# A change to a kernel

A Trainium2 kernel in Tile. Each change is traced through the code before it is run; then its result is given, and at the end why.

## The inputs

From the reference program:

~~~python
kernel_name = 'mk_perceiver_d1_seqx_r2_5fee95'
~~~

The reference program's inputs, by name, type and shape:

~~~text
x: float32 [32, 64, 512]
ctx_1024: float32 [32, 1601, 512]
mask_BxS2_bk0: bool [32, 1601]
L0_xattn_rms_scale: float32 [512]
L0_xattn_q_w: float32 [4, 512, 128]
L0_xattn_kv_w: float32 [2, 1, 512, 128]
L0_xattn_out_w: float32 [4, 128, 512]
L0_attn_WQ: float32 [512, 512]
L0_attn_WK: float32 [512, 512]
L0_attn_WV: float32 [512, 512]
L0_attn_WO: float32 [512, 512]
L0_ffn_W_fc: float32 [2048, 512]
L0_ffn_ln_w: float32 [2048]
L0_ffn_ln_b: float32 [2048]
L0_ffn_W_proj: float32 [512, 2048]
~~~

## The kernel

This version passes the check below. Parts that the changes do not touch are left out, as marked.

~~~python
from contextlib import ExitStack
import numpy as np
import concourse.bass as bass
import concourse.tile as tile
from concourse import mybir
from concourse._compat import with_exitstack
from concourse.masks import make_identity
F32 = mybir.dt.float32
I32 = mybir.dt.int32
F32R = mybir.dt.float32r
U8 = mybir.dt.uint8
AF = mybir.ActivationFunctionType
ALU = mybir.AluOpType
AX = mybir.AxisListType
PSUM = bass.MemoryType.PSUM
P = 128
B, T, D = 32, 64, 512
S = 1601
NT = B * T // P
DC = D // P
NH, HD = 4, 128
MASK_FILL = -2.3819763e38
HEADS, DK = 16, 32
CAUSAL_FILL = -3.0e38
FF = 2048
GA = 2
GT = 4
FC = FF // P
NC = -(-S // P)
NQ = NH * T
SPANS = [(0, 3 * P), (3 * P, 3 * P), (6 * P, 3 * P), (9 * P, S - 9 * P)]
HALVES = [7] * 4 + [6] * 7 + [5] * 6 + [4] * 5 + [3] * 5 + [2] * 4 + [1]
def paired():
    order = []
    for odd in (1, 0):
        of = [r for r in range(B) if HALVES[r] % 2 == odd]
        half = len(of) // 2
        order += [(of[k], of[-1 - k]) for k in range(half)]
    kinds = [(HALVES[r], HALVES[q]) for r, q in order]
    turn = [(7, 1), (7, 3), (5, 3), (5, 5), (6, 4), (4, 4), (6, 2)]
    return [r for kind in turn for pair, k in zip(order, kinds) if k == kind for r in pair]
ORDER = paired()
CAP = [HALVES[r] for r in ORDER]
PAIRS = list(zip(CAP[::2], CAP[1::2]))
# ... lines 45 to 47 left out
TABLE = [WHOLE.index(PART.get(k, k)) for k in PAIRS]
SKIP = [(sum(PART.get(k, k)) - sum(k)) // 2 for k in PAIRS]
# ... lines 50 to 52 left out
def perceiver_kernel(ctx: ExitStack, tc: tile.TileContext, a: dict, out: bass.AP):
# ... lines 54 to 57 left out
    const = ctx.enter_context(tc.tile_pool(name="const", bufs=1))
    xpool = ctx.enter_context(tc.tile_pool(name="xres", bufs=1))
    small = ctx.enter_context(tc.tile_pool(name="small", bufs=4))
    norm = ctx.enter_context(tc.tile_pool(name="norm", bufs=2))
# ... lines 62 to 65 left out
    neghalf = const.tile([P, HEADS], F32, name="neghalf")
    nc.vector.memset(neghalf, -0.5)
    xs = [xpool.tile([P, D], F32, tag=f"x{t}", name=f"x{t}") for t in range(NT)]
    bank = const.tile([P, 4, FF], F32, name="bank")
    attention_weights = {
        k: bank[:, i].rearrange("p (c d) -> p c d", d=D) for i, k in enumerate(("WQ", "WK", "WV", "WO"))
    }
    qT_all = bank.rearrange("p c (s h t) -> p (c s) h t", h=NH, t=T)
    def centred(src, gain, eps, name):
        stats = small.tile([P, 6], F32, tag="stats", name=f"stats_{name}")
        nc.vector.bn_stats(stats, src)
        mv = small.tile([P, 2], F32, tag="mv", name=f"mv_{name}")
        nc.vector.bn_aggr(mv, stats)
        rs = small.tile([P, 1], F32, tag="rs", name=f"rs_{name}")
        nc.vector.tensor_scalar(rs, mv[:, 1:2], gain, eps, ALU.mult, ALU.add)
        nc.gpsimd.tensor_tensor(rs, rs, neghalf[:, 0:1], ALU.pow)
# ... lines 82 to 87 stand in the diff
    turned_probs = wo.rearrange("p h (k q) -> p (h k) q", q=P)
    ints = const.tile([1, B + 1], I32, name="ints")
    with ExitStack() as st:
        q1 = st.enter_context(tc.tile_pool(name="q1", bufs=1))
        q2 = st.enter_context(tc.tile_pool(name="q2", bufs=2))
        q4 = st.enter_context(tc.tile_pool(name="q4", bufs=4))
        qs_t = st.enter_context(tc.tile_pool(name="qs_t", bufs=2, space=PSUM))
        qs_q = st.enter_context(tc.tile_pool(name="qs_q", bufs=4, space=PSUM))
        qs_r = st.enter_context(tc.tile_pool(name="qs_r", bufs=1, space=PSUM))
        wq = q1.tile([P, DC, NH, HD], F32, name="wq")
        scale1 = q1.tile([P, DC], F32, name="scale1")
        qcos = q1.tile([P, T], F32, name="qcos")
        qsin = q1.tile([P, T], F32, name="qsin")
        m8 = q1.tile([P, B, NC], U8, name="m8")
# ... lines 102 to 104 left out
        def fetch(t):
            raws[t] = q4.tile([P, D], F32, tag="xraw", name=f"xraw_{t}")
# ... lines 107 to 126 left out
        nc.vector.tensor_scalar(scale1, scale1, 1.0, None, ALU.add)
        def query_input(g):
            xT = q2.tile([P, DC, 2 * P], F32, tag="xT", name=f"xT_{g}")
            for i in range(2):
                t = 2 * g + i
                xn = centred(raws.pop(t), 1.0 + 1e-6, 1e-11, f"q{t}")
                tp = qs_t.tile([P, DC, P], F32, tag="tp", name=f"tpq_{t}")
                for c in range(DC):
                    nc.tensor.transpose(tp[:, c, :], xn[:, c * P : (c + 1) * P], ident)
                nc.scalar.copy(xT[:, :, i * P : (i + 1) * P], tp)
                if t + 4 < NT:
                    fetch(t + 4)
            return xT
        def queries(g, xT):
            for h in range(NH):
                ps = qs_q.tile([P, 4, T], F32, tag="q", name=f"q_{g}_{h}")
                for c in range(DC):
                    nc.tensor.matmul(
                        ps.rearrange("p b t -> p (b t)"),
                        wq[:, c, h, :],
                        xT[:, c, :],
# ... lines 148 to 150 left out
                t = q2.tile([P, 4, T], F32, tag="rt", name=f"rtq_{g}_{h}")
                u = q2.tile([P, 4, T], F32, tag="ru", name=f"ruq_{g}_{h}")
                wide = lambda v: v.unsqueeze(1).to_broadcast([v.shape[0], 4, T])
                nc.vector.tensor_tensor(t[:H], ps[H:], wide(qsin[H:]), ALU.mult)
                nc.vector.tensor_tensor(t[H:], ps[:H], wide(qsin[:H]), ALU.mult)
                nc.vector.tensor_tensor(u, ps, wide(qcos), ALU.mult)
                nc.gpsimd.tensor_tensor(qT_all[:, 4 * g : 4 * g + 4, h, :], u, t, ALU.add)
        def ranks():
            mf = q1.tile([P, B, NC], F32, name="mf")
            nc.vector.tensor_copy(mf, m8)
            halves = q1.tile([B, B, 2, NC], F32, name="halves")
            for k in range(2):
# ... lines 163 to 171 left out
                nc.vector.scalar_tensor_tensor(
                    halves[:, :, k],
# ... lines 174 to 177 left out
                    ALU.mult,
                )
            need = q1.tile([B, B], F32, name="need")
            nc.vector.tensor_reduce(need, halves.rearrange("p b k c -> p b (k c)"), AX.X, ALU.max)
            key = q1.tile([B, B], F32, name="key")
            nc.vector.scalar_tensor_tensor(key, need, float(B), table[:, 0], ALU.mult, ALU.add)
            own = q1.tile([B, B], F32, name="own")
            nc.vector.tensor_tensor(own, key, table[:, 1], ALU.mult)
            mine = q1.tile([B, 1], F32, name="mine")
            nc.vector.tensor_reduce(mine, own, AX.X, ALU.add)
            above = q1.tile([B, B], F32, name="above")
            nc.vector.tensor_scalar(above, key, mine, None, ALU.is_gt)
            rank = q1.tile([B, 1], F32, name="rank")
            nc.vector.tensor_reduce(rank, above, AX.X, ALU.add)
# ... lines 192 to 203 left out
        xT = query_input(0)
        for c in range(DC):
            (nc.gpsimd if c % 2 else nc.vector).tensor_scalar(
                wq[:, c], wq[:, c], scale1[:, c : c + 1], None, ALU.mult
            )
        for g in range(B // 4):
            after = query_input(g + 1) if g + 1 < B // 4 else None
            queries(g, xT)
            if g == 0:
                ranks()
                for c in range(DC):
                    nc.gpsimd.tensor_scalar(
                        wkv[:, c], wkv[:, c], scale1[:, c : c + 1], None, ALU.mult
                    )
            xT = after
# ... lines 219 to 221 left out
    def sequence(i, engine=mybir.EngineType.SP):
        return nc.values_load(
            ints[:, i : i + 1],
            engines=[engine],
            min_val=0,
            max_val=B - 1,
            skip_runtime_bounds_check_because="a permutation of the sequences, made by ranking them",
        )
    def cross_last():
# ... lines 231 to 233 left out
        p1 = st.enter_context(tc.tile_pool(name="p1", bufs=1))
# ... lines 235 to 239 left out
        ps_pt = st.enter_context(tc.tile_pool(name="ps_pt", bufs=2, space=PSUM))
        ps_m = st.enter_context(tc.tile_pool(name="ps_m", bufs=2, space=PSUM))
# ... lines 242 to 247 left out
        def parts(p):
            n, m = PAIRS[p]
            return (0, n * T), (n * T, m * T)
        def load(p):
# ... lines 252 to 254 left out
            for j in range(tiles(p)):
                nats[p, j] = natp.tile([P, D], F32, tag="nat", name=f"nat_{p}_{j}")
            for s, (v, (at, n)) in enumerate(zip(vals, parts(p))):
                src = a["ctxT"][bass.ds(v, 1)].rearrange("b (c p) s -> p (b c) s", p=P)
                nc.sync.dma_start(ct[:, :, at : at + n], src[:, :, S - n :])
                done = 0
                while done < n:
                    j, row = divmod(at + done, P)
                    w = min(P - row, n - done)
                    src = mem[bass.ds(v, 1), S - n + done : S - n + done + w, :]
                    nc.sync.dma_start(
                        nats[p, j][row : row + w, :], src.rearrange("b s d -> (b s) d")
                    )
                    done += w
                nc.sync.dma_start(
                    m8[:, at : at + n], a["mask"][bass.ds(v, 1), S - n :].to_broadcast([P, n])
                )
                nc.sync.dma_start(
                    xs[p][s * T : (s + 1) * T, :], a["x"][bass.ds(v, 1)].rearrange("b t d -> (b t) d")
# ... lines 274 to 289 left out
        def square(p, j):
            if j == 0:
                mss[p] = small.tile([P, WIN], F32, tag="ms", name=f"ms_{p}")
            sq = p1.tile([P, D], F32, tag="sq", name=f"sq_{p}_{j}")
            nc.scalar.activation(
                sq, nats.pop((p, j)), AF.Square, accum_out=mss[p][:, j : j + 1]
            )
        def inverse_rms(p):
            n = tiles(p)
            r = small.tile([P, WIN], F32, tag="rstd", name=f"rstd_{p}")
            nc.vector.tensor_scalar(r[:, :n], mss.pop(p)[:, :n], 1.0 / D, 1e-6, ALU.mult, ALU.add)
            nc.gpsimd.tensor_tensor(r[:, :n], r[:, :n], neghalf[:, :n], ALU.pow)
            rstds[p] = r
            bias = p2.tile([P, N], F32, tag="bias", name=f"bias_{p}")
            nc.gpsimd.tensor_scalar(
                bias[:, : n * P], m8s.pop(p)[:, : n * P], -1.0, -MASK_FILL, ALU.add, ALU.mult
            )
            biases[p] = bias
        def project(p, j):
            if j == 0:
                kvs[p] = late3.tile([P, WIN, 2, HD], F32, tag="kv", name=f"kv_{p}")
            ps = ps_kv.tile([P, 2, HD], F32, tag="kv", name=f"kvp_{p}_{j}")
# ... lines 312 to 319 left out
            nc.scalar.activation(kvs[p][:, j], ps, AF.Copy, scale=rstds[p][:, j : j + 1])
        def rotate(p):
            n, at = tiles(p), SKIP[p]
            kn = kvs[p][:, :n, 0]
            co, si = (tabs[p][:, k, at : at + n] for k in range(2))
            t = p1.tile([P, WIN, HD], F32, tag="rt", name=f"rt_{p}")
            kr = p2.tile([P, WIN, HD], F32, tag="kr", name=f"kr_{p}")
            nc.gpsimd.tensor_tensor(kr[:, :n], kn, co, ALU.mult)
            nc.vector.tensor_tensor(t[:, :n, :H], kn[:, :, H:], si[:, :, H:], ALU.mult)
            nc.vector.tensor_tensor(t[:, :n, H:], kn[:, :, :H], si[:, :, :H], ALU.mult)
            nc.gpsimd.tensor_tensor(kr[:, :n], kr[:, :n], t[:, :n], ALU.add)
            krs[p] = kr
        def turn_keys(p):
            n, kr = tiles(p), krs.pop(p)
            kT = p2.tile([P, N], F32, tag="kT", name=f"kT_{p}")
            for j0 in range(0, n, 4):
                m = min(4, n - j0)
                tp = ps_m.tile([P, 4 * P], F32, tag="mm", name=f"kt_{p}_{j0}")
                for j in range(m):
                    nc.tensor.transpose(tp[:, j * P : (j + 1) * P], kr[:, j0 + j, :], ident)
                nc.vector.tensor_copy(kT[:, j0 * P : (j0 + m) * P], tp[:, : m * P])
            kTs[p] = kT
        def logits(p, s):
            if s == 0:
                probs[p] = late3.tile([P, 2, N], F32, tag="pr", name=f"pr_{p}")
                tops[p] = small.tile([P, 2, 2], F32, tag="top", name=f"top_{p}")
            at, n = parts(p)[s]
            cols = slice(at, at + n)
            for k in range(2):
                ps = ps_lg.tile([P, 512], F32, tag="lg", name=f"lgp_{p}_{s}_{k}")
# ... lines 350 to 356 left out
                nc.vector.tensor_tensor_reduce(
# ... lines 358 to 362 left out
                    ALU.add,
# ... lines 364 to 366 left out
            nc.vector.tensor_scalar(tops[p][:, s], tops[p][:, s], -1.0, None, ALU.mult)
        def exponentials(p, s):
            if s == 0:
                tots[p] = small.tile([P, 2, 2], F32, tag="tot", name=f"tot_{p}")
            at, n = parts(p)[s]
# ... lines 372 to 386 left out
        def turn_probs(p):
            n, pr = tiles(p), probs.pop(p)
            pT = late2.tile([P, WIN, NQ], F32, tag="pT", name=f"pT_{p}")
            for j in range(0, n, 2):
                m = min(2, n - j)
                tp = ps_pt.tile([P, 2, NQ], F32, tag="pt", name=f"pt_{p}_{j}")
                for l in range(m):
                    at = slice((j + l) * P, (j + l + 1) * P)
# ... lines 395 to 399 left out
        def attend(p, pT):
            kv = kvs.pop(p)
            encT = late2.tile([P, NH, 2, T], F32, tag="encT", name=f"encT_{p}")
            encs = [ps_m.tile([P, NQ], F32, tag="mm", name=f"enc_{p}_{s}") for s in range(2)]
            for s, (at, n) in enumerate(parts(p)):
                done = 0
# ... lines 406 to 421 left out
            o = ps_m.tile([P, D], F32, tag="mm", name=f"xo_{p}")
# ... lines 423 to 436 left out
        for p in range(NT + 2):
            now, last, old = p < NT, 0 < p <= NT, p > 1
            n = tiles(p) if now else 0
            ahead = tiles(p + 1) if p + 1 < NT else 0
# ... lines 441 to 485 left out
        cross_out(NT - 1)
        st.close()
    def cross_all():
# ... lines 489 to 495 left out
        p1 = st.enter_context(tc.tile_pool(name="p1", bufs=1))
        ps_kv = st.enter_context(tc.tile_pool(name="ps_kv", bufs=3, space=PSUM))
        ps_lg = st.enter_context(tc.tile_pool(name="ps_lg", bufs=2, space=PSUM))
        ps_m = st.enter_context(tc.tile_pool(name="ps_m", bufs=2, space=PSUM))
# ... lines 500 to 503 left out
        def load_wide(b, k):
            s0, w = SPANS[k]
            ct = ctp.tile([P, DC, SPANS[-1][1]], F32, tag="ct", name=f"ct_{b}_{k}")
            src = a["ctxT"][b].rearrange("(c p) s -> p c s", p=P)
            nc.sync.dma_start(ct[:, :, :w], src[:, :, s0 : s0 + w])
            cts[b, k] = ct
        def load_long(b, c0):
            ids = range(c0, min(NC, c0 + 2))
            nat = natp.tile([P, 2, D], F32, tag="nat", name=f"nat_{b}_{c0}")
            if rows(ids[-1]) == P:
                src = mem[b, c0 * P : (ids[-1] + 1) * P, :]
                nc.sync.dma_start(nat, src.rearrange("(c p) d -> p c d", p=P))
# ... lines 516 to 518 left out
        def squares(b, c0):
            if c0 == 0:
                msqs[b] = small.tile([P, NC], F32, tag="msq", name=f"msq_{b}")
                rstds[b] = small.tile([P, NC], F32, tag="rstd", name=f"rstd_{b}")
            nat = nats.pop((b, c0))
            for j, c in enumerate(range(c0, min(NC, c0 + 2))):
                n = rows(c)
                sq = p1.tile([P, D], F32, tag="sq", name=f"sq_{b}_{c}")
                nc.scalar.activation(
                    sq[:n], nat[:n, j, :], AF.Square, accum_out=msqs[b][:n, c : c + 1]
                )
        def inverse_rms(b, c0, c1):
            n = rows(c1 - 1) if c1 - c0 == 1 else P
            m, r = msqs[b][:n, c0:c1], rstds[b][:n, c0:c1]
            nc.vector.tensor_scalar(r, m, 1.0 / D, 1e-6, ALU.mult, ALU.add)
            nc.gpsimd.tensor_tensor(r, r, neghalf[:n, : c1 - c0], ALU.pow)
# ... lines 535 to 542 left out
        for t in range(NT):
            nc.scalar.dma_start(xs[t], x_in[t * P : (t + 1) * P, :])
# ... lines 545 to 547 left out
        nc.gpsimd.tensor_scalar(bias, m8, -1.0, -MASK_FILL, ALU.add, ALU.mult)
        def keys(b, k):
# ... lines 550 to 552 left out
            ps = ps_kv.tile([P, 512], F32, tag="kv", name=f"pk_{b}_{k}")
# ... lines 554 to 557 left out
            t = p2.tile([P, SPANS[-1][1]], F32, tag="rt", name=f"rt_{b}_{k}")
            u = p2.tile([P, SPANS[-1][1]], F32, tag="ru", name=f"ru_{b}_{k}")
            at = slice(s0, s0 + w)
            nc.vector.tensor_tensor(t[:H, :w], ps[H:, :w], ksin[H:, at], ALU.mult)
            nc.vector.tensor_tensor(t[H:, :w], ps[:H, :w], ksin[:H, at], ALU.mult)
            nc.vector.tensor_tensor(u[:, :w], ps[:, :w], kcos[:, at], ALU.mult)
            nc.gpsimd.tensor_tensor(kTs[b][:, at], u[:, :w], t[:, :w], ALU.add)
        def values(b, k):
# ... lines 566 to 568 left out
            ct = cts.pop((b, k))
            ps = ps_kv.tile([P, 512], F32, tag="kv", name=f"pv_{b}_{k}")
# ... lines 571 to 574 left out
            vT = p2.tile([P, SPANS[-1][1]], F32, tag="vT", name=f"vT_{b}_{k}")
            nc.scalar.copy(vT[:, :w], ps[:, :w])
            vTs[b, k] = vT
        def values_turned(b, k):
            vT, v, r = vTs.pop((b, k)), vs[b], rstds[b]
            tp = ps_m.tile([P, 4, HD], F32, tag="mm", name=f"vt_{b}_{k}")
            c0 = SPANS[k][0] // P
            ids = range(c0, c0 + 3 if k < 3 else NC)
            for j, c in enumerate(ids):
                n = rows(c)
                nc.tensor.transpose(tp[:n, j, :], vT[:, j * P : j * P + n], ident)
            nc.vector.tensor_tensor(
                v[:, c0 : c0 + 3, :],
                tp[:, :3, :],
                r[:, c0 : c0 + 3].unsqueeze(2).to_broadcast([P, 3, HD]),
                ALU.mult,
            )
            if k == 3:
                n = rows(NC - 1)
                nc.scalar.activation(
                    v[:n, NC - 1, :], tp[:n, 3, :], AF.Copy, scale=r[:n, NC - 1 : NC]
                )
        def logits(b):
            qT = qT_all[:, b].rearrange("p h t -> p (h t)")
            kT, r = kTs.pop(b), rstds.pop(b)
            mx = p2.tile([P, 2, NQ], F32, tag="mx", name=f"mx_{b}")
            lgs[b] = []
            for c0 in range(0, NC, 2):
                ps = ps_lg.tile([P, 2, NQ], F32, tag="lg", name=f"ps_{b}_{c0}")
                lg = lgp.tile([P, 2, NQ], F32, tag="lg", name=f"lg_{b}_{c0}")
                ids = range(c0, min(NC, c0 + 2))
                for j, c in enumerate(ids):
# ... lines 607 to 610 left out
                for j, c in enumerate(ids):
                    n = rows(c)
                    nc.vector.tensor_scalar(
# ... lines 614 to 617 left out
                        ALU.mult,
                        ALU.add,
# ... lines 620 to 623 left out
                elif c0 > 2:
                    nc.vector.tensor_tensor(mx[:n, :m], mx[:n, :m], lg[:n, :m], ALU.max)
                lgs[b].append(lg)
            nc.vector.tensor_tensor(mx[:, 0], mx[:, 0], mx[:, 1], ALU.max)
            mxs[b] = mx
        def exponentials(b):
            mx = mxs.pop(b)
            tp = ps_m.tile([P, 2, P], F32, tag="mm", name=f"mt_{b}")
            for j in range(2):
                nc.tensor.transpose(tp[:, j, :], mx[:, 0, j * P : (j + 1) * P], ident)
            top = small.tile([P, 2], F32, tag="top", name=f"top_{b}")
            nc.vector.tensor_reduce(top, tp, AX.X, ALU.max)
            diag = p1.tile([P, 2, P], F32, tag="diag", name=f"diag_{b}")
            for j in range(2):
                nc.vector.tensor_scalar(diag[:, j, :], ident, top[:, j : j + 1], None, ALU.mult)
            mb = ps_m.tile([P, NQ], F32, tag="mm", name=f"mb_{b}")
            nc.tensor.matmul(mb, ones, diag.rearrange("p j q -> p (j q)"), start=True, stop=True)
            for i, lg in enumerate(lgs[b]):
# ... lines 642 to 644 left out
                nc.vector.tensor_tensor(
                    part, part, mb[:n].unsqueeze(1).to_broadcast([n, m, NQ]), ALU.subtract
                )
                nc.scalar.activation(part, part, AF.Exp)
        def attend(b):
            lg, v = lgs.pop(b), vs.pop(b)
# ... lines 651 to 657 left out
            nc.gpsimd.tensor_tensor(tot, lg[0], lg[1], ALU.add)
            for i in range(2, len(lg)):
                m = min(2, NC - 2 * i)
                n = rows(2 * i + m - 1)
                nc.gpsimd.tensor_tensor(tot[:n, :m], tot[:n, :m], lg[i][:n, :m], ALU.add)
            nc.gpsimd.tensor_tensor(tot[:, 0], tot[:, 0], tot[:, 1], ALU.add)
            sums = ps_m.tile([P, NQ], F32, tag="mm", name=f"sums_{b}")
            nc.tensor.matmul(sums, ones, tot[:, 0], start=True, stop=True)
            inv = p2.tile([P, NQ], F32, tag="inv", name=f"inv_{b}")
            nc.vector.reciprocal(inv, sums)
# ... lines 668 to 670 left out
            nc.vector.tensor_tensor(
# ... lines 672 to 674 left out
                ALU.mult,
            )
        def cross_out(t):
            encT = encTs.pop(t)
            o = ps_m.tile([P, D], F32, tag="mm", name=f"xo_{t}")
# ... lines 680 to 683 left out
            nc.vector.tensor_tensor(xs[t], o, xs[t], ALU.add)
        squares(0, 0)
        squares(0, 2)
# ... lines 687 to 691 left out
        for c0 in range(4, NC, 2):
            squares(0, c0)
        inverse_rms(0, 4, NC - 1)
        inverse_rms(0, NC - 1, NC)
        for b in range(B):
            ahead = list(range(0, NC, 2)) if b + 1 < B else []
            for k in range(4):
                if b + 1 < B:
                    for c0 in ahead[2 * k : 2 * k + 2]:
# ... lines 701 to 703 left out
                if b + 1 < B:
                    load_wide(b + 1, k)
                    for c0 in ahead[2 * k : 2 * k + 2]:
                        squares(b + 1, c0)
# ... lines 708 to 723 left out
        cross_out(NT - 1)
        st.close()
    W_fc = lambda j: a["W_fcT"][j // 4 * P : (j // 4 + 1) * P, j % 4 * D : (j % 4 + 1) * D]
    W_proj = lambda j: a["W_projT"][j * P : (j + 1) * P, :]
    pieces = [W_fc(j) for j in range(FC)] + [W_proj(j) for j in range(FC)]
    absums = const.tile([P, 2 * FC], F32, name="absums")
    thr = const.tile([P, 2, 2], F32, name="thr")
    def load_piece(pool, j, why):
        r = pool.tile([P, D], F32, tag="raw", name=f"raw_{why}_{j}")
        nc.sync.dma_start(r, pieces[j])
        return r
    def magnitude(j, r):
        nc.vector.tensor_reduce(
            absums[:, j : j + 1], r, AX.X, ALU.add, apply_absolute_value=True
        )
    def thresholds(psum):
        one = small.tile([P, 2], F32, tag="absone", name="absone")
        nc.vector.tensor_reduce(
            one, absums.rearrange("p (k j) -> p k j", k=2), AX.X, ALU.add
        )
        tot = psum.tile([P, D], F32, tag="mm", name="abstot")
        nc.tensor.matmul(tot[:, 0:2], ones, one, start=True, stop=True)
        nc.vector.tensor_scalar(thr[:, 0], tot[:, 0:2], 0.5 / (FF * D), 0.5e-6, ALU.mult, ALU.add)
        nc.vector.tensor_scalar(thr[:, 1], thr[:, 0], -1.0, None, ALU.mult)
    def compare(pool, j, w):
        r, k = load_piece(pool, j, "q"), j // FC
        nc.vector.tensor_scalar(w, r, thr[:, 1, k : k + 1], None, ALU.is_lt)
        nc.vector.scalar_tensor_tensor(
            w, r, thr[:, 0, k : k + 1], w.bitcast(F32), ALU.is_gt, ALU.subtract
        )
    def halves(hi, lo, src):
        nc.vector.tensor_copy(hi, src)
        nc.vector.tensor_tensor(lo, src, hi.bitcast(F32), ALU.subtract)
    def rest(store, measured):
        st = ExitStack()
        fw = st.enter_context(tc.tile_pool(name="fw", bufs=1))
        wf = fw.tile([P, DC, FF], F32R, name="wf")
        wp = fw.tile([P, FC, D], F32R, name="wp")
        lnw = fw.tile([P, FC], F32, name="lnw")
        lnb = fw.tile([P, FC], F32, name="lnb")
        sums = fw.tile([P, 2, D], F32, name="sums")
        lnp = fw.tile([P, FC, 4], F32R, name="lnp")
        pick = fw.tile([4, 2, P], F32, name="pick")
        nc.scalar.dma_start(lnw, a["ln_w"])
# ... lines 768 to 780 stand in the diff
                    ps = psum.tile([P, D], F32, tag=tag, name=f"spread_{k}")
                    nc.tensor.matmul(ps, pick[:, k, :], side[:4], start=True, stop=True)
                    nc.scalar.copy(Wwb[:, k], ps)
            return spread
        first = [fw.tile([P, DC, GT * P], F32R, name=f"fx{k}_0") for k in ("h", "l")]
        so_far = [None, None]
        def slot(n):
            return bank[:, n % FC // 4, n % 4 * D : (n % 4 + 1) * D]
        def ffn_input(t):
            return centred(xs[t], 1.0, 1e-5, f"f{t}")
        def ffn_turned(t, xn, to, ps_t, t_tag):
            tp = ps_t.tile([P, DC, P], F32, tag=t_tag, name=f"ftp_{t}")
# ... lines 793 to 800 stand in the diff
                for c in range(DC):
                    nc.tensor.matmul(
                        ps,
                        wf[:, c, cols],
                        part[:, c, :],
                        start=(i == 0 and c == 0),
                        stop=(i == 1 and c == DC - 1),
                    )
            g = slot(n)
# ... lines 810 to 821 stand in the diff
            done = self_attention(sa, wf, wp, first, ffn_input, ffn_turned, hidden, sides, measured)
        feed_forward(st, wp, lnw, Wwb, sums, first, slot, ffn_input, ffn_turned, hidden, done, store)
        st.close()
    def self_attention(st, wf, wp, first, ffn_input, ffn_turned, hidden, sides, measured):
        raw = st.enter_context(tc.tile_pool(name="raw", bufs=2))
        p1 = st.enter_context(tc.tile_pool(name="a1", bufs=1))
        p2 = st.enter_context(tc.tile_pool(name="a2", bufs=2))
        ps_m = st.enter_context(tc.tile_pool(name="as_m", bufs=3, space=PSUM))
        ps_s = st.enter_context(tc.tile_pool(name="as_s", bufs=1, space=PSUM))
        ps_o = st.enter_context(tc.tile_pool(name="as_o", bufs=1, space=PSUM))
        ws = attention_weights
        cmask = p1.tile([P, T], F32, name="cmask")
        nc.sync.dma_start(cmask, a["cmask"])
        pT = turned_probs
        nc.gpsimd.memset(pT, 0.0)
        if not measured:
            for j in range(2 * FC):
# ... lines 839 to 846 stand in the diff
                tp = ps_m.tile([P, DC, P], F32, tag="mm", name=f"atp_{g}_{t}")
                for c in range(DC):
                    nc.tensor.transpose(tp[:, c, :], xn[:, c * P : (c + 1) * P], ident)
                nc.scalar.copy(xT[:, :, t * P : (t + 1) * P], tp)
            return xT
        made = {}
        def heads(g, xT, order=range(6)):
            QT = p2.tile([P, DC, GA * P], F32, tag="QT", name=f"QT_{g}")
            KT = p2.tile([P, DC, GA * P], F32, tag="KT", name=f"KT_{g}")
            V = p2.tile([P, GA, D], F32, tag="V", name=f"V_{g}")
            made[g] = QT, KT, V
            def turned(w, dst, m0, copy):
                ps = ps_m.tile([P, 2, GA * P], F32, tag="mm", name=f"a{w}_{g}_{m0}")
                for m in range(2):
                    for c in range(DC):
                        nc.tensor.matmul(
                            ps[:, m, :],
                            ws[w][:, c, (m0 + m) * P : (m0 + m + 1) * P],
                            xT[:, c, :],
# ... lines 866 to 868 left out
                copy(dst[:, m0 : m0 + 2, :], ps)
            def values(i):
                ps = ps_m.tile([P, D], F32, tag="mm", name=f"aV_{g}_{i}")
                for c in range(DC):
                    nc.tensor.matmul(
                        ps,
                        xT[:, c, i * P : (i + 1) * P],
                        ws["WV"][:, c, :],
                        start=(c == 0),
                        stop=(c == DC - 1),
                    )
                nc.scalar.copy(V[:, i, :], ps)
            for k in order:
                if k % 3 == 0:
                    turned("WQ", QT, 2 * (k // 3), nc.scalar.copy)
                elif k % 3 == 1:
                    turned("WK", KT, 2 * (k // 3), nc.vector.tensor_copy)
# ... lines 886 to 896 stand in the diff
            s = p1.tile([P, HEADS, T], F32, tag="s", name=f"s_{i}")
            cols = slice(t * P, (t + 1) * P)
            sc = ps_s.tile([P, 4, DC, P], F32, tag="sc", name=f"sc_{i}")
            for m in range(DC):
                for r in range(4):
                    part = slice(r * DK, (r + 1) * DK)
                    nc.tensor.matmul(
                        sc[:, r, m, :], QT[part, m, cols], KT[part, m, cols], start=True, stop=True
                    )
            for b in range(2):
                half = slice(b * T, (b + 1) * T)
                nc.vector.scalar_tensor_tensor(
                    s[half],
# ... lines 910 to 912 left out
                    ALU.mult,
                    ALU.add,
                )
            mx = small.tile([P, HEADS], F32, tag="amx", name=f"amx_{i}")
            nc.vector.tensor_reduce(mx, s, AX.X, ALU.max)
            nc.gpsimd.tensor_tensor(
                s, s, mx.unsqueeze(2).to_broadcast([P, HEADS, T]), ALU.subtract
# ... lines 920 to 922 left out
        def normalise(i, s):
            tot = small.tile([P, HEADS], F32, tag="atot", name=f"atot_{i}")
            nc.vector.tensor_reduce(tot, s, AX.X, ALU.add)
            nc.vector.reciprocal(tot, tot)
            nc.vector.tensor_tensor(
                s, s, tot.unsqueeze(2).to_broadcast([P, HEADS, T]), ALU.mult
            )
        def turn(i, s):
            pairs = s.rearrange("p (j e) k -> p j (e k)", e=2)
            into = pT.rearrange("p (j e) q -> p j e q", e=2)
            for j in range(0, HEADS // 2, 4):
                tp = ps_m.tile([P, 4, P], F32, tag="mm", name=f"aptp_{i}_{j}")
                for k in range(4):
                    nc.tensor.transpose(tp[:, k, :], pairs[:, j + k, :], ident)
                for b in range(2):
                    half = slice(b * T, (b + 1) * T)
                    for e in range(2):
                        eng = nc.vector.tensor_copy if e else nc.scalar.copy
                        eng(into[half, j : j + 4, e, half], tp[e * T : (e + 1) * T, :, half])
        def mix(i):
            V, t = made[i // GA][2], i % GA
# ... lines 944 to 951 left out
                        start=True,
                        stop=True,
                    )
            oT = p1.tile([P, DC, P], F32, tag="aoT", name=f"aoT_{i}")
            nc.scalar.copy(oT, po)
            return oT
        def self_out(i, oT):
            ps = ps_m.tile([P, D], F32, tag="mm", name=f"aout_{i}")
            for c in range(DC):
                nc.tensor.matmul(
                    ps, oT[:, c, :], ws["WO"][:, c, :], start=(c == 0), stop=(c == DC - 1)
                )
            nc.vector.tensor_tensor(xs[i], ps, xs[i], ALU.add)
# ... lines 965 to 1005 stand in the diff
        ft = st.enter_context(tc.tile_pool(name="ft", bufs=3))
        fq = st.enter_context(tc.tile_pool(name="fq", bufs=2))
        ps_m = st.enter_context(tc.tile_pool(name="fs_m", bufs=2, space=PSUM))
        ps_t = st.enter_context(tc.tile_pool(name="fs_t", bufs=2, space=PSUM))
        ps_y = st.enter_context(tc.tile_pool(name="fs_y", bufs=GT, space=PSUM))
        second = [fx.tile([P, DC, GT * P], F32R, name=f"fx{k}_1") for k in ("h", "l")]
        inputs = [first, second]
        G = NT // GT
        last = G * FC
        stats = {}
        def measure(g):
            ps = ps_t.tile([P, D], F32, tag="tp", name=f"fst_{g}")
            for t in range(GT):
                for k in range(2):
                    i = k * GT + t
                    nc.tensor.matmul(
                        ps[:, i : i + 1],
                        sums[:, k, t * P : (t + 1) * P],
                        ones[:, 0:1],
                        start=True,
                        stop=True,
                    )
            m = small.tile([P, 2, GT], F32, tag="fm", name=f"fm_{g}")
            nc.vector.tensor_scalar(
                m, ps[:, : 2 * GT].rearrange("p (k t) -> p k t", k=2), 1.0 / FF, None, ALU.mult
            )
            rs = small.tile([P, GT], F32, tag="frs", name=f"frs_{g}")
            nc.vector.tensor_tensor(rs, m[:, 0], m[:, 0], ALU.mult)
            nc.vector.tensor_tensor(rs, m[:, 1], rs, ALU.subtract)
            nc.vector.tensor_scalar(rs, rs, 0.0, 1e-5, ALU.max, ALU.add)
            nc.gpsimd.tensor_tensor(rs, rs, neghalf[:, :GT], ALU.pow)
# ... lines 1037 to 1058 stand in the diff
                    y,
                    part[:, t, :],
                    wp[:, c, :],
# ... lines 1062 to 1100 stand in the diff
        max_val=1,
        skip_runtime_bounds_check_because="the result of a comparison",
    )
    def store_ranked(t):
        for i in (2 * t, 2 * t + 1):
            half = slice(i % 2 * T, i % 2 * T + T)
            queue, engine = nc.sync, mybir.EngineType.SP
            if t >= NT - GT and i % 2:
                queue, engine = nc.scalar, mybir.EngineType.Activation
            put = queue.dma_start(
                out[bass.ds(sequence(i, engine), 1)].rearrange("b t d -> (b t) d"), xs[t][half, :]
            ).ins
            tc.declare_no_dep(put, group="stores", reason="each sequence is stored once, by its rank")
            tc.add_to_no_dep_group("stores", put)
    def store_plain(t):
        nc.sync.dma_start(out2[t * P : (t + 1) * P, :], xs[t])
# ... lines 1117 to 1129 left out
def rotations(k):
    at = np.concatenate([np.arange(S - n * T, S) for n in k])
    t = np.stack(rotary(at)).reshape(2, -1, P, HD).transpose(2, 0, 1, 3)
# ... lines 1133 to 1141 left out
def constants():
# ... lines 1143 to 1146 left out
    made = {
# ... lines 1148 to 1157 left out
    return {n: np.ascontiguousarray(v, dtype=np.float32) for n, v in made.items()}
def kernel(**inputs):
    import concourse.bacc as bacc
    from concourse.bass_utils import run_bass_kernel_spmd
    given = {n: np.asarray(v) for n, v in inputs.items()}
# ... lines 1163 to 1175 left out
    arrays["ln_w"] = given["L0_ffn_ln_w"].reshape(FC, P).T
    arrays["ln_b"] = given["L0_ffn_ln_b"].reshape(FC, P).T
# ... lines 1178 to 1184 left out
    out = nc.dram_tensor("out_0_dram", (B, T, D), F32, kind="ExternalOutput").ap()
# ... lines 1186 to 1189 left out
~~~

## The check

Each version is built for the chip and then run in the instruction-level simulator with its race detector on. The run must end, and the outputs must be finite and agree with the reference within bounds. A version can fail by a data race, a semaphore race, a deadlock, NaN or inf, wrong values, a read of memory that it has not written, or a refusal by the build. The simulator fills memory that was never written with NaN and refuses most reads of bytes that still belong to an earlier tile. Tile gives a tile its slot at its first write; tiles of one tag take their slots in the order in which the code first writes them, while other ready work may be reordered; a deadlock over slots is found when the kernel is built.

## Change 1, to the kernel above

~~~diff
--- before.py
+++ after.py
@@ -82,6 +82,39 @@
         xn = norm.tile([P, D], F32, tag="xn", name=f"xn_{name}")
         nc.vector.tensor_scalar(xn, src, mv[:, 0:1], rs, ALU.subtract, ALU.mult)
         return xn
+    def spreads(srcs, eps, name):
+        made = []
+        for k, src in enumerate(srcs):
+            stats = small.tile([P, 6], F32, tag="stats", name=f"stats_{name}_{k}")
+            nc.vector.bn_stats(stats, src)
+            mv = small.tile([P, 2], F32, tag="mv", name=f"mv_{name}_{k}")
+            nc.vector.bn_aggr(mv, stats)
+            rs = small.tile([P, 1], F32, tag="rs", name=f"rs_{name}_{k}")
+            nc.vector.tensor_scalar(rs, mv[:, 1:2], eps, None, ALU.add)
+            nc.gpsimd.tensor_tensor(rs, rs, neghalf[:, 0:1], ALU.pow)
+            made.append((src, mv, rs, f"{name}_{k}"))
+        return made
+    def apply(made):
+        xns = []
+        for src, mv, rs, name in made:
+            xn = norm.tile([P, D], F32, tag="xn", name=f"xn_{name}")
+            nc.vector.tensor_scalar(xn, src, mv[:, 0:1], rs, ALU.subtract, ALU.mult)
+            xns.append(xn)
+        return xns
+    Engine = mybir.EngineType
+    def in_order(begin, kinds=(Engine.PE, Engine.DVE, Engine.Activation, Engine.Pool)):
+        before = {}
+        for ins in nc.cur_bb.bb.instructions[begin:]:
+            if ins.engine not in kinds or isinstance(ins, mybir.BassTileRelease):
+                continue
+            if ins.engine in before:
+                tc.add_manual_dep(
+                    ins,
+                    before[ins.engine],
+                    mybir.DependencyInfo(mybir.DependencyClass.NoSync, mybir.DependencyReason.DATA),
+                    reason="in order",
+                )
+            before[ins.engine] = ins.name
     H = HD // 2
     wkv = const.tile([P, DC, 2, HD], F32, name="wkv")
     wo = const.tile([P, NH, D], F32, name="wo")
@@ -768,13 +801,12 @@
         nc.scalar.dma_start(lnb, a["ln_b"])
         nc.scalar.dma_start(pick, a["pick"])
         Wwb = wkv.rearrange("p c k h -> p (c k h)").rearrange("p (k d) -> p k d", k=2)
-        def sides(psum, tag, pool, s_tag):
+        def sides(psum, tag, side):
             ps = psum.tile([P, D], F32, tag=tag, name="sides")
             for c in range(FC):
                 nc.tensor.matmul(
                     ps[:4], lnp[:, c, :], wp[:, c, :], start=(c == 0), stop=(c == FC - 1)
                 )
-            side = pool.tile([P, D], F32, tag=s_tag, name="side")
             nc.vector.tensor_copy(side[:4], ps[:4])
             def spread():
                 for k in range(2):
@@ -793,8 +825,9 @@
             for c in range(DC):
                 nc.tensor.transpose(tp[:, c, :], xn[:, c * P : (c + 1) * P], ident)
             at = slice(t % GT * P, (t % GT + 1) * P)
-            halves(to[0][:, :, at], to[1][:, :, at], tp)
-        def hidden(n, fx, ps_m, m_tag, squares, sq_tag, adder):
+            nc.scalar.copy(to[0][:, :, at], tp)
+            nc.vector.tensor_tensor(to[1][:, :, at], tp, to[0][:, :, at].bitcast(F32), ALU.subtract)
+        def hidden(n, fx, ps_m, m_tag, squares, sq_tag):
             cols = slice(n % FC * P, (n % FC + 1) * P)
             ps = ps_m.tile([P, GT * P], F32, tag=m_tag, name=f"fh_{n}")
             for i, part in enumerate(fx):
@@ -810,12 +843,14 @@
             nc.scalar.activation(g, ps, AF.Gelu)
             sq = squares.tile([P, D], F32, tag=sq_tag, name=f"fsq_{n}")
             nc.scalar.activation(sq, g, AF.Square)
-            if n % FC == 0:
-                so_far[:] = g, sq
-            else:
-                nc.gpsimd.tensor_tensor(sums[:, 0], so_far[0], g, ALU.add)
-                adder.tensor_tensor(sums[:, 1], so_far[1], sq, ALU.add)
-                so_far[:] = sums[:, 0], sums[:, 1]
+            def add():
+                if n % FC == 0:
+                    so_far[:] = g, sq
+                else:
+                    nc.gpsimd.tensor_tensor(sums[:, 0], so_far[0], g, ALU.add)
+                    nc.vector.tensor_tensor(sums[:, 1], so_far[1], sq, ALU.add)
+                    so_far[:] = sums[:, 0], sums[:, 1]
+            return add
         with ExitStack() as sa:
             for k, src in enumerate((lnw, lnb)):
                 halves(lnp[:, :, 2 * k], lnp[:, :, 2 * k + 1], src)
@@ -839,8 +874,8 @@
                 magnitude(j, load_piece(raw, j, "g"))
         def piece_of(j):
             return wf[:, j // 4, j % 4 * D : (j % 4 + 1) * D] if j < FC else wp[:, j - FC, :]
-        def centred_group(g):
-            return [centred(xs[g * GA + t], 1.0, 1e-5, f"a{g}_{t}") for t in range(GA)]
+        def group_spreads(g):
+            return spreads([xs[g * GA + t] for t in range(GA)], 1e-5, f"a{g}")
         def turned_group(g, xns):
             xT = p1.tile([P, DC, GA * P], F32, tag="xT", name=f"axT_{g}")
             for t, xn in enumerate(xns):
@@ -886,11 +921,16 @@
                 else:
                     values(k // 3)
                 yield
+        adds = []
         def first_hidden():
             for n in range(12):
-                hidden(n, first, ps_m, "mm", raw, "raw", nc.vector)
+                adds.append(hidden(n, first, ps_m, "mm", raw, "raw"))
                 if n % 2:
                     yield
+        def add_up():
+            for add in adds:
+                add()
+            adds.clear()
         def exponentials(i):
             g, t = divmod(i, GA)
             QT, KT, _ = made[g]
@@ -965,41 +1005,60 @@
         ends = [0, 2, 4, 6, 8, 10, 12, 14, 16, 19, 22, 25, 28, 30, 32]
         chores = {i: range(*ends[i : i + 2]) for i in range(NT - 2)}
         groups = NT // GA
-        xT = turned_group(0, centred_group(0))
+        xT = turned_group(0, apply(group_spreads(0)))
+        begin = len(nc.cur_bb.bb.instructions)
         for k, _ in enumerate(heads(0, xT, (0, 1, 3, 4, 2, 5))):
             if k == 0:
-                xns = centred_group(1)
+                xns = apply(group_spreads(1))
             if k == 3:
                 s = exponentials(0)
         thresholds(ps_m)
         xT = turned_group(1, xns)
-        xns = None
+        sp = fsp = None
         for i in range(NT):
             g, t = divmod(i, GA)
+            ahead = g + 2 < groups
+            k = (i - 5) // 2
+            begun = list(chores.get(i, ()))
             if t == 0:
                 steps = heads(g + 1, xT) if g + 1 < groups else first_hidden()
             next(steps)
             normalise(i, s)
+            add_up()
             next(steps)
-            if t == 0 and g + 2 < groups:
-                xns = centred_group(g + 2)
             turn(i, s)
+            add_up()
+            if t == 0:
+                if 5 < i < 13:
+                    xns = apply(fsp)
+                if ahead:
+                    sp = group_spreads(g + 2)
+            else:
+                if ahead:
+                    axns = apply(sp)
+                if 4 < i < 12:
+                    fsp = spreads([xs[k]], 1e-5, f"f{k}")
+            for j in begun[2:]:
+                compare(raw, j, piece_of(j))
             next(steps)
+            if t == 0:
+                if 5 < i < 13:
+                    ffn_turned(k, xns[0], first, ps_m, "mm")
+            elif ahead:
+                xT = turned_group(g + 2, axns)
             oT = mix(i)
             if i + 1 < NT:
                 s = exponentials(i + 1)
+            else:
+                spread()
+            add_up()
             self_out(i, oT)
-            for j in chores.get(i, ()):
+            for j in begun[:2]:
                 compare(raw, j, piece_of(j))
-            if t == GA - 1 and g + 2 < groups:
-                xT = turned_group(g + 2, xns)
-            if i in (5, 7, 9, 11):
-                k = (i - 5) // 2
-                ffn_turned(k, ffn_input(k), first, ps_m, "mm")
             if i == NT - 2:
-                spread = sides(ps_m, "mm", raw, "raw")
-            if i == NT - 1:
-                spread()
+                side = p1.tile([P, DC, GA * P], F32, tag="xT", name="side")
+                spread = sides(ps_m, "mm", side.rearrange("p c t -> p (c t)")[:, :D])
+        in_order(begin)
         return 12
     def feed_forward(st, wp, lnw, Wwb, sums, first, slot, ffn_input, ffn_turned, hidden, done, store):
         fx = st.enter_context(tc.tile_pool(name="fx", bufs=1))
@@ -1037,22 +1096,38 @@
             nmr = small.tile([P, GT], F32, tag="fnmr", name=f"fnmr_{g}")
             nc.vector.scalar_tensor_tensor(nmr, m[:, 0], -1.0, rs, ALU.mult, ALU.mult)
             stats[g] = rs, nmr
+        def biased(g, t):
+            x = xs[g * GT + t]
+            nc.gpsimd.tensor_tensor(x, x, Wwb[:, 1], ALU.add)
         def others(g, t):
             x = xs[g * GT + t]
-            nc.gpsimd.tensor_tensor(x, x, Wwb[:, 1], ALU.add)
             nc.vector.scalar_tensor_tensor(
                 x, Wwb[:, 0], stats[g][1][:, t : t + 1], x, ALU.mult, ALU.add
             )
+        def finish(g, t):
+            i = g * GT + t
+            nc.vector.scalar_tensor_tensor(
+                xs[i], ys[t], stats[g][0][:, t : t + 1], xs[i], ALU.mult, ALU.add
+            )
+            store(i)
         def split(n):
             c = n % FC
-            hi = ft.tile([P, GT, P], F32R, tag="hTh", name=f"hTh_{n}")
-            lo = ft.tile([P, GT, P], F32R, tag="hTl", name=f"hTl_{n}")
+            at = n - (last - 8)
+            if 0 <= at < 4:
+                hi, lo = (f[:, at].rearrange("p (t q) -> p t q", q=P) for f in first)
+            elif at == 7:
+                hi, lo = (f[:, 0].rearrange("p (t q) -> p t q", q=P) for f in second)
+            else:
+                hi = ft.tile([P, GT, P], F32R, tag="hTh", name=f"hTh_{n}")
+                lo = ft.tile([P, GT, P], F32R, tag="hTl", name=f"hTl_{n}")
             g = slot(n).rearrange("p (t q) -> p t q", q=P)
             w = lnw[:, c : c + 1]
-            nc.vector.tensor_scalar(hi, g, w, None, ALU.mult)
+            if n < 10:
+                nc.scalar.activation(hi, g, AF.Copy, scale=w)
+            else:
+                nc.vector.tensor_scalar(hi, g, w, None, ALU.mult)
             nc.vector.scalar_tensor_tensor(lo, g, w, hi.bitcast(F32), ALU.mult, ALU.subtract)
             return hi, lo
-        inputs_at = {n: GT + k for k, n in enumerate((0, 2, 4, 6, 11, 14, 17, 20, 27, 30, 33, 36))}
         def product(y, t, c, parts):
             for i, part in enumerate(parts):
                 nc.tensor.matmul(
@@ -1062,39 +1137,48 @@
                     start=(c == 0 and i == 0),
                     stop=(c == FC - 1 and i == 1),
                 )
-        made, ys, waiting = done, None, []
-        ahead = [split(0), split(1)]
-        for n in range(last):
+        inputs_at = {n: GT + k for k, n in enumerate((0, 2, 4, 6, 11, 14, 17, 20, 27, 30, 33, 36))}
+        made, waiting = done, []
+        begin = len(nc.cur_bb.bb.instructions)
+        parts = {n: split(n) for n in range(2)}
+        for n in range(last - 8):
             g, c = divmod(n, FC)
             if c == 0:
                 ys = [ps_y.tile([P, D], F32, tag="y", name=f"y_{g}_{t}") for t in range(GT)]
             if made < last and (n >= 8 or n % 2 == 0):
-                hidden(made, inputs[made // FC % 2], ps_m, "mm", fq, "sq", nc.vector)
+                hidden(made, inputs[made // FC % 2], ps_m, "mm", fq, "sq")()
                 made += 1
-            if n + 2 < last:
-                ahead.append(split(n + 2))
-            if n == last - 2:
-                for t in range(GT):
-                    product(ys[t], t, c, ahead[0])
-                    product(ys[t], t, c + 1, ahead[1])
-            elif n < last - 1:
-                parts = ahead.pop(0)
-                for t in range(GT):
-                    product(ys[t], t, c, parts)
+            if n + 2 < last - 8:
+                parts[n + 2] = split(n + 2)
+            if last - 13 <= n < last - 9:
+                parts[n + 5] = split(n + 5)
+            for t in range(GT):
+                product(ys[t], t, c, parts[n])
+            del parts[n]
             if c == 8:
                 measure(g)
             if 10 <= c < 10 + GT:
+                biased(g, c - 10)
                 others(g, c - 10)
+            if g == G - 1 and c < GT:
+                biased(g, c)
             for t, xn in waiting:
                 ffn_turned(t, xn, inputs[t // GT % 2], ps_t, "tp")
             waiting = [(inputs_at[n], ffn_input(inputs_at[n]))] if n in inputs_at else []
             if c == FC - 1:
                 for t in range(GT):
-                    i = g * GT + t
-                    nc.vector.scalar_tensor_tensor(
-                        xs[i], ys[t], stats[g][0][:, t : t + 1], xs[i], ALU.mult, ALU.add
-                    )
-                    store(i)
+                    finish(g, t)
+        for n in range(last - 8, last):
+            if n not in parts:
+                parts[n] = split(n)
+        for t in range(GT):
+            for c in range(FC - 8, FC):
+                if t == 0 and c == FC - 4:
+                    measure(G - 1)
+                product(ys[t], t, c, parts[last - FC + c])
+            others(G - 1, t)
+            finish(G - 1, t)
+        in_order(begin, (Engine.Pool,))
     fits = nc.values_load(
         ints[:, B:],
         min_val=0,
~~~

### Trace

1. Hunks in diff order.
- a. New `spreads`/`apply` split `centred`: tags stats, mv, rs (small, bufs 4), xn (norm, bufs 2). New `in_order` chains each engine's instructions with NoSync edges.
- b. `sides` takes `side` from its caller.
- c. `ffn_turned`: the hi copy from PSUM `tp` moves to ScalarE; `hidden` drops `adder`.
- d. `hidden` returns the additions into `sums` as `add`.
- e. `group_spreads` replaces `centred_group`.
- f. `first_hidden` queues the adds; `add_up` issues them. `sq` uses tag "raw" (bufs 2).
- g. Attention loop reordered; `side` takes tag "xT" (p1, bufs 1); `in_order` covers PE, DVE, ACT, Pool.
- h. `biased`/`others`/`finish`; `split` writes into `first`/`second` near the end, and on ScalarE for n < 10.
- i. Feed-forward loop ends at `last - 8` = 56, then a tail; `in_order` on Pool.

2. Tag "raw", two slots. NT = 16, groups = 8. `first_hidden` runs at i = 14, 15, three `next` per trip, two chunks per `next`.
- i=14, first `next`: sq0, sq1 take both slots. `add_up`: add0 only records `so_far = g0, sq0`; add1 reads sq0 and sq1 on DVE. Both are released.
- Second `next`: sq2, sq3; after `turn`, `add_up` reads them.
- Third `next`: sq4, sq5; read by the `add_up` before `self_out`.
- `chores` covers i = 0..13, so no `compare` takes "raw" here, and `side` has left that tag.
- i=15 repeats with sq6..11; the final `add_up` clears `adds` after n = 11.
Can a Square wait on an add queued behind it? Each pair's readers are issued before the next pair's writers, and between a pair and its adds stand only `normalise`, `turn`, or `mix`, `exponentials` and `spread`, none of which use "raw". No cycle.

3. Tags mv and rs, four slots. At even i, `sp` makes two of each, held until `apply(sp)` at i+1. At odd i in 5..11, `fsp` makes one after that `apply`, held until `apply(fsp)` at i+1, which precedes the new `sp`. At most two are live. The in-place Pool pow reads what DVE wrote, a dependency Tile tracks.

4. Tag "xn", two slots. At i=5, `axns = apply(sp)` takes both, and `turned_group` reads them after the third `next`. At i=6, `apply(fsp)` takes one, read by `ffn_turned` in the same trip. At i=7 both are free again. In the prologue, `xns` of group 1 live until `turned_group(1, xns)` with no xn allocation between.

5. Index k. Odd i = 5, 7, 9, 11 give k = 0..3; even i = 6, 8, 10, 12 give (1, 3, 5, 7)//2 = 0..3, so `fsp` and `ffn_turned` agree. `xs[k]` was finished by `self_out(k)` at trip k < 5. `group_spreads(g + 2)` reads tiles 2g+4, 2g+5 before their `self_out`, as attention needs. `first` is complete at i=12, before `hidden(0)` at i=14.

6. Tag "xT", one slot. At odd i, `turned_group(g + 2)` follows the sixth `next` of `heads(g + 1)`, whose last matmuls precede the transposes on PE; the ScalarE copy into the new xT waits only on earlier PE work. The last xT (group 7) is consumed at i=13, so `side` at i=14 finds the slot free. [P, 4·256][:, :512] is written on `[:4]` by `tensor_copy` and read on `[:4]` by `spread`.

7. Compare order. `begun[2:]` handles j = 18, 21, 24, 27 early; each writes its own `piece_of(j)`. All 32 are done by i=13, before `hidden` and `sides`. `spread` is defined at the end of i=14 and called at i=15.

8. PSUM "mm", three slots, in forced order. Each tile's reader follows its matmuls before two more allocations: `spread_0`, `spread_1` are copied at once, `ffn_turned`'s `tp` is read at once. In `ffn_turned`, DVE reads `tp` and `to[0]`, which ScalarE writes, so the two PSUM reads are ordered; the Trainium skill, "PSUM — Partial Sum Buffer", states that simultaneous reads of one bank by two engines collide, and the read of `to[0]` prevents that. One PSUM input only. ScalarE writing an F32R tile is new; the Trainium skill does not say whether it is accepted.

9. Timing of `hidden`. `made` starts at 12; n = 0, 2, 4, 6 make 12..15; from n = 8, chunk n+8 is made, reaching 63 at n=55. `split(n + 5)` for n = 51..54 reads slots 56..59, while chunk n+8 = 59..62 exists. `split(n + 2)` runs up to 55. The tail splits 60..63 after chunk 63.

10. Reuse of `first` and `second`. Chunks 32..47 read `first`; the last is made at n=39. Splits 56..59 write `first[:, 0..3]` from n=51. `inputs_at` maps n = 11..20 to tiles 8..11 (`first`, written from n=12, after chunk 15 at n=6) and 27..36 to tiles 12..15 (`second`; chunk 31 at n=23, chunk 48 at n=40, last write n=37). Split 63 writes `second[:, 0]` after chunk 63 is issued. `f[:, at]` is 512 wide, four blocks of 128.

11. Tags hTh/hTl, three slots. Main loop: n, n+1, n+2 live. Tail: at = 4, 5, 6 take three slots after parts 54 and 55 are consumed by the n=54, 55 products. Their own readers come later on PE and block nothing earlier.

12. Statistics and residual terms. `measure(g)` at c == 8: n=8 makes chunk 16, whose add only records; `sums` is next written at n=9, after `measure(0)`. n=24 makes 32 and n=40 makes 48, likewise. Chunk 16's `sq` lives to add17 in `fq` (bufs 2): two live. For g=3, c runs 0..7: `biased` at c < 4 only; `measure(3)` comes in the tail after chunk 63, before `others(3, 0)`. Tiles 12..15 were normalised at n ≤ 36, before `biased` at 48..51. For g = 1, 2, `biased(g, c - 10)` follows that group's `ffn_input`; for g = 0 it follows `apply(fsp)` in the attention loop. `parts[48 + c]` covers 56..63, `start` at c=0 and `stop` at c=15 hold per bank.

13. Slot overwrite. Chunk n+8 writes the slot of chunk n−8, already split. `bank` also holds the attention weights: chunks 0..11 fill `bank[:, 0..2]` (WQ, WK, WV), last read at i=13; WO in row 3 is written only from chunk 12, after `self_out(15)`.

14. `in_order` call form. The argument order of `add_manual_dep` is (instruction, name, info); each edge points to the earlier instruction, consistent with program order, so the edges alone form no cycle. No control flow is printed between `begin` and the call.

15. Weighing. Data order, indices and slot counts close on printed lines. The riskiest new spot is the two-slot "raw" tag under forced order, closed by the three `add_up()` calls; next is the write into `first`, closed by chunk 47 being made at n=39. What remains is builder acceptance of the ScalarE F32R writes and of the manual edges. The forecast is a pass.

Verdict before the run: it passes the check (chance of passing: 72 in 100).

### Result

The version passed the check. It also gave the right result on a Trainium2 chip.

## Why change 1 passed

A near version deadlocked:

~~~text
DeadlockException: Deadlock detected!
Tile mv_f8_5963 (needed by I-5964, InstBNStatsAggregate from kernel.py::78) is waiting for a slot of tag 'mv' of pool 'small' (bufs=4); all of that tag's slots are held by mv_f4_5649, mv_f5_5703, mv_f6_5757, mv_f7_5811.
Tile stats_f12_6505 (needed by I-6506, InstBNStats from kernel.py::76) is waiting for a slot of tag 'stats' of pool 'small' (bufs=4); all of that tag's slots are held by stats_f10_6193, stats_f11_6287, stats_f8_5961, stats_f9_6059.
Tile fsq_9_5500 (needed by I-5501, InstActivation from kernel.py::846) is waiting for a slot of tag 'raw' of pool 'raw' (bufs=2); all of that tag's slots are held by fsq_8_5488, side_5444.
[cut]
~~~

From that version to this one:

~~~diff
--- before.py
+++ after.py
@@ -802,5 +802,5 @@
         nc.scalar.dma_start(pick, a["pick"])
         Wwb = wkv.rearrange("p c k h -> p (c k h)").rearrange("p (k d) -> p k d", k=2)
-        def sides(psum, tag, pool, s_tag):
+        def sides(psum, tag, side):
             ps = psum.tile([P, D], F32, tag=tag, name="sides")
             for c in range(FC):
@@ -808,5 +808,4 @@
                     ps[:4], lnp[:, c, :], wp[:, c, :], start=(c == 0), stop=(c == FC - 1)
                 )
-            side = pool.tile([P, D], F32, tag=s_tag, name="side")
             nc.vector.tensor_copy(side[:4], ps[:4])
             def spread():
@@ -1058,5 +1057,6 @@
                 compare(raw, j, piece_of(j))
             if i == NT - 2:
-                spread = sides(ps_m, "mm", raw, "raw")
+                side = p1.tile([P, DC, GA * P], F32, tag="xT", name="side")
+                spread = sides(ps_m, "mm", side.rearrange("p c t -> p (c t)")[:, :D])
         in_order(begin)
         return 12
~~~

The tightest place is tag "raw" (`bufs=2`) at i = 14 and 15. Each `next(steps)` of `first_hidden` writes two `sq` tiles, and their DVE reads are now deferred to `add_up()`, so a pair fills both slots until its adds run. The rule: a tile keeps its slot until its last access, here a read, and `in_order(begin)` fixes the order on PE, DVE, ACT and Pool.

In the near version `sides(ps_m, "mm", raw, "raw")` put `side` in that tag at the end of i = 14, held until `spread()` in i = 15. The message shows `fsq_9_5500` waiting while `fsq_8_5488` and `side_5444` hold the slots. `fsq_8` is read in the `add_up()` after `turn`, on DVE behind `turn`'s DVE copies. Each of those likely waits on the ScalarE copy coded just before it, which reads the same PSUM tile, and that ScalarE copy stands behind the blocked Square. `side` is freed by `spread()`, later still on PE. Chunks 6 and 7 likely got through on one slot because their `add_up()` follows only `normalise`. The "mv" and "stats" waits are likely downstream.

The earlier kernel also had `side` in "raw", but added each `sq` at once and forced no order. The passing version keeps both slots free with `side = p1.tile([P, DC, GA * P], F32, tag="xT", name="side")`; the last `xT` is consumed at i = 13.

The trace in hindsight. Steps 2 and 6 decided it: "`side` has left that tag", and the "xT" slot is free from i = 13. Step 2's list of what stands between a pair and its adds, "`normalise`, `turn`, or `mix`, `exponentials` and `spread`", holds for all three `next` calls of both trips, and no other count of the trace fails on recount. Step 8's claim that each "mm" tile's reader follows in time rested partly on left-out lines of `mix` and `exponentials`, and step 14 on a guess about `add_manual_dep`. The result settles both doubts of step 15: ScalarE F32R writes and the manual edges build and run correctly on the chip.

To carry over. When a change defers the readers of a tag's tiles and pins engine order with `in_order`, count the tiles of that tag live at each first write, long-held ones such as `side` included, against `bufs`, and check that each slot's last reader does not queue behind the waiting writer.
